# A change to a kernel

A Trainium2 kernel in raw Bass for eight cores. Each change is traced through the code before it is run; then its result is given, and at the end why.

## The inputs

From the reference program:

~~~python
kernel_name = 'mk_adj_preln_d1_adj_r2_3d3795'
_drawn_inputs = setup_inputs
def setup_inputs(seed: int=0):
    np.random.seed(seed)
    _w = jnp.asarray
    def _rec_inputs():
        import jax
        import jax.numpy as jnp
        _gk = jax.random.key(seed)
        x = -1.394e-06 + 0.9999 * jax.random.normal(jax.random.fold_in(_gk, 1), (8192, 256), jnp.float32)
        _a = jax.random.bernoulli(jax.random.fold_in(_gk, 2), 0.000488281, (8192, 8192))
        _a = jnp.logical_or(_a, jnp.swapaxes(_a, -1, -2))
        _a = jnp.logical_or(_a, jnp.eye(8192, dtype=bool))
        adj = _a.astype(jnp.int32)
        return (x, adj)
    x, adj = _rec_inputs()
    def _L0_gnn_setup():
        import jax, jax.numpy as jnp
        import numpy as np
        N = 4096
        IN_F = 256
        OUT_F = 256
        ALPHA = 0.2
        NEG_BIG = -9000000000000000.0
        key = jax.random.key(seed)
        k1, k2, k3, k4 = jax.random.split(key, 4)
        adjacency = jax.random.randint(k1, (N, N), 0, 2, dtype=jnp.int32)
        features = jax.random.normal(k2, (N, IN_F), dtype=jnp.float32)
        W = jax.random.normal(k3, (IN_F, OUT_F), dtype=jnp.float32) * (1.0 / np.sqrt(IN_F))
        attn = jax.random.normal(k4, (2 * OUT_F, 1), dtype=jnp.float32) * 0.05
        return {'adjacency': adjacency, 'features': features, 'W': W, 'attn': attn}
    _L0_gnn_all = _L0_gnn_setup()
    _L0_gnn_in = {k: v for k, v in _L0_gnn_all.items() if k in ('W', 'attn')}
    del _L0_gnn_all
    return {'x': x, 'adj': adj, 'L0_gnn_W': _L0_gnn_in['W'], 'L0_gnn_attn': _L0_gnn_in['attn']}
def setup_inputs(seed=0):
    import zlib
    import numpy as np
    out = dict(_drawn_inputs(seed))
    spreads = {}
    factors = {}
    for name, (base, spread) in spreads.items():
        noise = np.random.default_rng([zlib.crc32(name.encode()), seed]).standard_normal(out[name].shape)
        drawn = base * np.exp(spread * noise) if base else spread * noise
        out[name] = jnp.asarray(drawn.astype(out[name].dtype))
    for name, factor in factors.items():
        out[name] = (out[name] * factor).astype(out[name].dtype)
    return out
~~~

## The kernel

This version passes the check below. Parts that the changes do not touch are left out, as marked.

~~~python
import math
from contextlib import ExitStack
import numpy as np
import concourse.bass as bass
import concourse.mybir as mybir
FP32 = mybir.dt.float32
FP16 = mybir.dt.float16
BF16 = mybir.dt.bfloat16
I32 = mybir.dt.int32
ALU = mybir.AluOpType
ACT = mybir.ActivationFunctionType
AX = mybir.AxisListType
CORES = 8
PART = 128
N, F, O = 8192, 256, 256
ROWS = N // CORES
OWN = ROWS // PART
TILES = N // PART
GROUP = OWN
GROUPS = TILES // GROUP
KC = F // PART
PAIR = 2
PAIRS = TILES // PAIR
SLOPE = 0.2
LN_EPS = 1e-5
MASKED = 9e15
WEIGHT_SCALE = 64.0
VALUE_SCALE = 1024.0
SCORE_MOST = 5.9
SCORE_LEAST = -7.7
RDEN_MOST = 1.0
EDGE = 2.0 ** 96
REST_BITS = 13
X_RING, ADJ_RING, MASK_RING, WORD_RING, VALUE_RING = 2, 4, 6, 8, 3
MASK_LEAD = 4
HELD, HELD_BEFORE, HELD_BEFORE_FIRST = 5, 1, 3
BY_ACT = (2, 5) + (4,) * (GROUPS - 2)
ACT_OUTS = 4
NORM_STEPS = 2
PACK_STEPS = 3
WARM_FIRST, WARM_SECOND, WARM_THIRD = 12, 14, 8
CHUNK = 1024
CHUNKS = N // CHUNK
FOURS = TILES // 4
def build_program(nc):
    x_dram = nc.dram_tensor("x_nodes", [GROUPS, PART, GROUP, F], FP32, kind="ExternalInput").ap()
    adj_dram = nc.dram_tensor("adj_columns", [PAIRS, PART, PAIR, ROWS], I32, kind="ExternalInput").ap()
    adj_row_dram = nc.dram_tensor("adj_rows", [OWN, PART, N], I32, kind="ExternalInput").ap()
    w_dram = nc.dram_tensor("w_rows", [PART, KC, O], FP32, kind="ExternalInput").ap()
    score_dram = nc.dram_tensor("w_columns_attn", [PART, KC * F + 2 * KC], FP32, kind="ExternalInput").ap()
    out_dram = nc.dram_tensor("out_rows", [OWN, PART, O], FP32, kind="ExternalOutput").ap()
    s2_dram = nc.dram_tensor("s2_row", [TILES, PART], FP32, kind="Internal").ap()
    ctx = ExitStack()
    with ctx:
        def sb(name, shape, dt):
            return ctx.enter_context(nc.sbuf_tensor(name, shape, dt))
        def sem(name):
            return ctx.enter_context(nc.semaphore(name))
        ident = sb("ident", [PART, PART], FP32)
        ones = sb("ones", [PART, PART], FP32)
        neg_half = sb("neg_half", [PART, GROUP], FP32)
        ln_weight = sb("ln_weight", [PART, 1], FP32)
        ln_value = sb("ln_value", [PART, 1], FP32)
        w_sb = sb("w_sb", [PART, KC, O], FP32)
        score_sb = sb("score_sb", [PART, KC * F + 2 * KC], FP32)
        wT_sb = score_sb[:, 0:KC * F].rearrange("p (c f) -> p c f", c=KC)
        attn_col = score_sb[:, KC * F:].rearrange("p (c a) -> p c a", c=KC)
        wa_bc = sb("wa_bc", [PART, 2, F], FP32)
        x_own = sb("x_own", [PART, GROUP, F], FP32)
        stats = sb("stats", [PART, TILES, 6], FP32)
        mean_var = sb("mean_var", [PART, TILES, 2], FP32)
# ... lines 72 to 86 left out
        r_high = sb("r_high", [PART, OWN], FP32)
        r_word = sb("r_word", [PART, OWN], FP32)
        r_bc = sb("r_bc", [PART, ROWS], FP32)
        dot_out = sb("dot_out", [PART, GROUP, F], BF16)
        rden = sb("rden", [PART, OWN], FP32)
        mean_rows = sb("mean_rows", [PART, 2, F], FP32)
        mean_T = sb("mean_T", [PART, 2, KC * PART], FP32)
        neg_part = sb("neg_part", [PART, 2, O], FP32)
        exp_part = sb("exp_part", [PART, 2, O], FP32)
        x_plus = sb("x_plus", [PART, 2, O], FP32)
        out_rows = sb("out_rows_sb", [PART, OWN, O], FP32)
        extremes = sb("extremes", [PART, 4], FP32)
        within = sb("within", [PART, 4], FP32)
        all_within = sb("all_within", [PART, 1], FP32)
        over_any = sb("over_any", [PART, 1], I32)
        s2T = sb("s2T", [TILES, PART], FP32)
        shift = sb("shift", [PART, TILES], FP32)
        neg_max = sb("neg_max", [PART, 2], FP32)
        g_den = sb("g_den", [PART, 2], FP32)
        WORDS = {"x": X_RING * GROUP * F, "centred": 2 * GROUP * F, "adj": ADJ_RING * PAIR * ROWS,
                 "mask": MASK_RING * ROWS // 2, "word": WORD_RING * ROWS,
                 "value": VALUE_RING * GROUP * (F + 2)}
        GENERAL = TILES * F + 2 * N + 4 * CHUNK + 2 * 4 * PART
# ... lines 110 to 114 left out
        def part_of(name):
            return arena[:, start[name]:start[name] + WORDS[name]]
# ... lines 117 to 123 left out
        HIGH, REST = 0, 1
# ... lines 125 to 136 left out
        def high_half(words):
            return words.bitcast(FP16).rearrange("p (t two) -> p t two", two=2)[:, :, 1]
        def rest_half(words):
            return words.bitcast(FP16).rearrange("p (t two) -> p t two", two=2)[:, :, 0]
        acc = [ctx.enter_context(nc.psum_tensor(f"acc{t}", [PART, 512], FP32)) for t in range(OWN)]
        ps_r = [acc[0], acc[OWN // 2]]
        ps_wa = [acc[2][:, 0:F], acc[3][:, 0:F]]
        ps_within = acc[0][:, F:F + 1]
        const_ready = sem("const_ready")
        w_loaded = sem("w_loaded")
        attn_loaded = sem("attn_loaded")
        x_first = [sem(f"x_first{i}") for i in range(GROUP // 2)]
        x_loaded = [sem(f"x_loaded{i}") for i in range(X_RING)]
        adj_loaded = [sem(f"adj_loaded{i}") for i in range(ADJ_RING)]
        wa_done = sem("wa_done")
# ... lines 152 to 176 left out
        word_ready = sem("word_ready")
        word_used = sem("word_used")
        row_summed = sem("row_summed")
        rden_ready = sem("rden_ready")
        mean_rows_ready = sem("mean_rows_ready")
        mean_T_done = sem("mean_T_done")
        mean_T_ready = sem("mean_T_ready")
        h_done = sem("h_done")
        neg_ready = sem("neg_ready")
        exp_part_ready = sem("exp_part_ready")
        x_plus_ready = sem("x_plus_ready")
        out_ready = sem("out_ready")
        out_stored = sem("out_stored")
        check_step = sem("check_step")
        within_ready = sem("within_ready")
        within_summed = sem("within_summed")
# ... lines 193 to 212 left out
        g_meanT_ready = sem("g_meanT_ready")
# ... lines 214 to 219 left out
        def x_tile(j):
            return x_own[:, j, :] if j < GROUP else x_ring[:, (j // GROUP - 1) % X_RING, j % GROUP, :]
        def group_of(n):
            return slice(n * GROUP, (n + 1) * GROUP)
        def load_flag(eng):
            eng.wait_ge(over_ready, 1)
            return eng.value_load(over_any[0:1, 0:1], min_val=0, max_val=1)
        def in_general(eng, flag, hinted, general):
            eng.wait_ge(out_stored, 16 * OWN)
            name = f"general_{eng.engine.value}"
            eng.br_eq(flag, 0, on_true=name + "_end", on_false=name).branch_hint(hinted, "LikelyTaken")
            with nc.body(name, valid_engines=[eng.engine]):
                general()
                eng.br(name + "_end")
            nc.switch_bb(name + "_end")
        def act_measured(n):
            return sum(BY_ACT[:n])
        PARTS = ((0, GROUP // 2), (GROUP // 2, GROUP)) + tuple((n * GROUP, (n + 1) * GROUP) for n in range(1, GROUPS))
        PART_STARTS = {first: p for p, (first, _) in enumerate(PARTS)}
        def tiles_of(p):
            return slice(*PARTS[p])
        def last_part(n):
            return n + 1
        def chain_before(n):
            return n * NORM_STEPS + (n + 1 if n else 0) * PACK_STEPS
        def chain_normed(p):
            return p * PACK_STEPS + max(p, 1) * NORM_STEPS
        FIRST_STEPS = (GROUP - BY_ACT[0]) // 2
        VALUES_IN = ((0, 1), (2,), (3,), (4,), (5,), (6,), (7,), ())
        HIGHS_IN = ((0, 1, 2), (3,), (4,), (5,), (6,), (7,), (), ())
        ACT_MEASURED_IN = (((), (3,), (4,), (), (), (), (), ()),) \
            + (((0,), (1,), (2,), (3,), (), (), (), ()),) * (GROUPS - 1)
        MEASURED_IN = (((), (), (5,), (6, 7), (), (), (), ()),) \
            + (((4,), (5,), (6,), (7,), (), (), (), ()),) * (GROUPS - 1)
        OWN_DOTTED_BEFORE, OWN_DOTTED_AT = (4, 5), (6, 7)
        SCORED_AT, PACK_AT = 1, 2
        CENTRED_IN = ((), (), (), (0, 1), (2, 3), (4, 5), (6, 7), ())
        DOTTED_IN = ((), (), (), (), (0, 1), (2, 3), (4, 5), (6, 7))
        block = ctx.enter_context(nc.Block())
        @block.sync
        def _(sync):
            def load_x(n):
                if n - X_RING >= 1:
                    sync.wait_ge(centred_ready, (n - X_RING + 1) * GROUP)
                sync.dma_start(x_ring[:, (n - 1) % X_RING, :, :], x_dram[n]).then_inc(x_loaded[(n - 1) % X_RING], 16)
            def load_adj(m):
                if m >= ADJ_RING:
                    sync.wait_ge(mask_ready, (m - ADJ_RING + 1) * PAIR)
                sync.dma_start(adj_ring[:, m % ADJ_RING, :, :], adj_dram[m]).then_inc(adj_loaded[m % ADJ_RING], 16)
# ... lines 269 to 272 left out
            load_adj(0)
            sync.dma_start(w_sb[:, :, :], w_dram).then_inc(w_loaded, 16)
            per_group = GROUP // PAIR
            for m in range(1, PAIRS):
# ... lines 277 to 281 left out
            for t in range(OWN):
                if t == OWN - 1:
                    flag = load_flag(sync)
                sync.wait_ge(out_ready, t + 1)
                sync.dma_start(out_dram[t], out_rows[:, t, :]).then_inc(out_stored, 16)
            def general():
                for n in range(GROUPS):
                    sync.dma_start(g_feat[:, group_of(n), :], x_dram[n]).then_inc(g_x_loaded, 16)
                sync.wait_ge(g_s2T_ready, 1)
                sync.dma_start(s2_dram, s2T[:, :]).then_inc(g_s2_stored, 16)
                sync.wait_ge(g_s2_stored, 16)
                s2_row = s2_dram.rearrange("(one t) p -> one (t p)", one=1)
                sync.dma_start(g_s2, s2_row.to_broadcast([PART, N])).then_inc(g_s2_loaded, 16)
                for t in range(OWN):
                    for c in range(CHUNKS):
                        n = CHUNKS * t + c
                        if n:
                            sync.wait_ge(g_adj_read, n)
                        sync.dma_start(g_adj, adj_row_dram[t][:, c * CHUNK:(c + 1) * CHUNK]).then_inc(g_adj_loaded, 16)
                    sync.wait_ge(g_out_ready, t + 1)
                    sync.dma_start(out_dram[t], out_rows[:, 0, :]).then_inc(g_out_stored, 16)
                    sync.wait_ge(g_out_stored, 16 * t + 16)
# ... lines 304 to 319 left out
        def _(act):
            def make_mask(j):
                m = j // PAIR
                if j % PAIR == 0:
                    act.wait_ge(adj_loaded[m % ADJ_RING], 16 * (m // ADJ_RING + 1))
                if j >= MASK_RING:
                    act.wait_ge(word_ready, j - MASK_RING + 1)
                nc.scalar.activation(mask[:, j % MASK_RING, :], adj_ring[:, m % ADJ_RING, j % PAIR, :], ACT.Relu,
                                     scale=EDGE).then_inc(mask_ready, 1)
            def mean_by_act(n, k):
                if n == 0:
                    act.wait_ge(x_first[k // 2], 16)
                elif k == 0:
                    act.wait_ge(x_loaded[(n - 1) % X_RING], 16 * ((n - 1) // X_RING + 1))
                j, count = n * GROUP + k, act_measured(n) + k
                if count >= ACT_OUTS:
                    act.wait_ge(act_squares_ready, count - ACT_OUTS + 1)
                nc.scalar.activation(act_out[:, count % ACT_OUTS, :], x_tile(j), ACT.Copy, scale=-1.0 / F,
                                     accum_out=neg_mean[:, j:j + 1]).then_inc(act_mean_ready, 1)
            def squares_by_act(n, k):
                j, count = n * GROUP + k, act_measured(n) + k
                act.wait_ge(act_mean_ready, count + 1)
                nc.scalar.activation(act_out[:, count % ACT_OUTS, :], x_tile(j), ACT.Square, bias=neg_mean[:, j:j + 1],
                                     accum_out=sum_sq[:, j:j + 1]).then_inc(act_squares_ready, 1)
            def centre(n, k):
                if k < BY_ACT[n]:
                    act.wait_ge(act_mean_ready, act_measured(n) + k + 1)
                elif n == 0:
                    act.wait_ge(mean_ready, (k - BY_ACT[0]) // 2 + 1)
                elif k == BY_ACT[n]:
                    act.wait_ge(mean_ready, FIRST_STEPS + n)
                if n >= 2 and k == 0:
                    act.wait_ge(value_ready, (n - 1) * GROUP)
                j = n * GROUP + k
                nc.scalar.activation(centred[:, n % 2, k, :], x_tile(j), ACT.Relu, bias=neg_mean[:, j:j + 1]) \
                    .then_inc(centred_ready, 1)
            def exps(p):
                act.wait_ge(s2_ready, p + 1)
                nc.scalar.activation(u_all[:, tiles_of(p)], s2_all[:, tiles_of(p)], ACT.Exp,
                                     bias=ln_weight[:, 0:1], scale=1.0 - SLOPE).then_inc(exp_ready, 1)
                nc.scalar.activation(d_all[:, tiles_of(p)], s2_all[:, tiles_of(p)], ACT.Exp,
                                     bias=ln_value[:, 0:1], scale=SLOPE).then_inc(exp_ready, 1)
            def value_high(n, k):
                j = n * GROUP + k
                if j in PART_STARTS:
                    act.wait_ge(scale_ready, PART_STARTS[j] + 1)
                if n >= VALUE_RING:
                    act.wait_ge(word_used, j - VALUE_RING * GROUP + 1)
                nc.scalar.activation(values[:, n % VALUE_RING, k, HIGH, 0:F], centred[:, n % 2, k, :], ACT.Copy,
                                     scale=value_scale[:, j:j + 1]).then_inc(high_ready, 1)
            def keep_wa(a):
                act.wait_ge(wa_done, a + 1)
                nc.scalar.activation(wa_bc[:, a, :], ps_wa[a], ACT.Copy).then_inc(wa_ready, 1)
            def keep_r(half):
                rows = slice(half * ROWS // 2, (half + 1) * ROWS // 2)
                act.wait_ge(r_spread, half + 1)
                nc.scalar.activation(r_bc[:, rows], ps_r[half][:, :], ACT.Copy).then_inc(r_ready, 1)
            for k in range(BY_ACT[0]):
                mean_by_act(0, k)
# ... lines 379 to 405 left out
            for g in range(GROUPS):
                n = g + 1
                if g == GROUPS // 2:
                    hinted = act.mark_branch_hint_location()
                for k in range(GROUP):
                    j = g * GROUP + k
                    if g == 0 and k == SCORED_AT:
                        exps(1)
                    if n < GROUPS:
                        for i in ACT_MEASURED_IN[g][k]:
                            mean_by_act(n, i)
                    for i in HIGHS_IN[k]:
                        if g > 0 or k > 0:
                            value_high(g, i)
                    if n < GROUPS:
# ... lines 421 to 426 left out
                    if j + MASK_LEAD < TILES:
                        make_mask(j + MASK_LEAD)
            def mean_of(t):
                act.wait_ge(rden_ready, t + 1)
                if t >= 2:
                    act.wait_ge(mean_T_done, t - 1)
                nc.scalar.activation(mean_rows[:, t % 2, :], acc[t][:, 0:F], ACT.Copy, scale=rden[:, t:t + 1]) \
                    .then_inc(mean_rows_ready, 1)
            def elu_neg(t):
                act.wait_ge(h_done, t + 1)
                if t >= 2:
                    act.wait_ge(out_ready, t - 1)
                nc.scalar.activation(neg_part[:, t % 2, :], acc[t][:, F:F + O], ACT.Relu, scale=-1.0) \
                    .then_inc(neg_ready, 1)
            def elu_exp(t):
                act.wait_ge(neg_ready, t + 1)
                nc.scalar.activation(exp_part[:, t % 2, :], neg_part[:, t % 2, :], ACT.Exp, scale=-1.0) \
                    .then_inc(exp_part_ready, 1)
            for t in range(OWN + 1):
                if t < OWN:
                    mean_of(t)
                if t > 0:
                    elu_neg(t - 1)
                    elu_exp(t - 1)
            flag = load_flag(act)
            def general():
                act.wait_ge(g_x_loaded, 16 * GROUPS)
                act.wait_ge(g_shift_ready, 1)
                for j in range(TILES):
                    last = nc.scalar.activation(g_feat[:, j, :], g_feat[:, j, :], ACT.Relu, bias=shift[:, j:j + 1],
                                                scale=rstd[:, j:j + 1])
                last.then_inc(g_feat_ready, 1)
                for t in range(OWN):
                    act.wait_ge(g_max_ready, t + 1)
                    nc.scalar.activation(g_score, g_score, ACT.Exp, bias=neg_max[:, 1:2], accum_out=g_den[:, 0:1]) \
                        .then_inc(g_w_ready, 1)
                    act.wait_ge(g_h_done, t + 1)
                    nc.scalar.activation(neg_part[:, 0, :], acc[3][:, 0:O], ACT.Relu, scale=-1.0) \
                        .then_inc(g_neg_ready, 1)
                    act.wait_ge(g_neg_ready, t + 1)
                    nc.scalar.activation(exp_part[:, 0, :], neg_part[:, 0, :], ACT.Exp, scale=-1.0) \
                        .then_inc(g_exp_ready, 1)
            in_general(act, flag, hinted, general)
        @block.vector
        def _(dve):
            def measure(n, k):
                j = n * GROUP + k
                if n == 0 and k % 2 == 0:
                    dve.wait_ge(x_first[k // 2], 16)
                if n > 0 and k == BY_ACT[n]:
                    dve.wait_ge(x_loaded[(n - 1) % X_RING], 16 * ((n - 1) // X_RING + 1))
                nc.vector.bn_stats(stats[:, j, :], x_tile(j)).then_inc(stats_done, 1)
            def means(first, end, step):
                groups_begun = (end - 1) // GROUP + 1
                dve.wait_ge(stats_done, end - act_measured(groups_begun))
                for j in range(first, end):
                    last = nc.vector.bn_aggr(mean_var[:, j, :], stats[:, j, :])
                last.then_inc(aggregated, 1)
                dve.wait_ge(aggregated, step + 1)
                nc.vector.tensor_scalar(neg_mean[:, first:end], mean_var[:, first:end, 0], -1.0, None, ALU.mult) \
                    .then_inc(mean_ready, 1)
            def means_of_group(n):
                means(n * GROUP + BY_ACT[n], (n + 1) * GROUP, FIRST_STEPS + n - 1)
# ... lines 490 to 506 left out
            def dot(n, k, a, raw, dotted, place):
                j = n * GROUP + k
                dve.wait_ge(centred_ready, j + 1)
                nc.vector.scalar_tensor_tensor(out=dot_out[:, place, :], in0=centred[:, n % 2, k, :], scalar=1.0,
                                               in1=wa_bc[:, a, :], op0=ALU.mult, op1=ALU.mult,
                                               accum_out=raw[:, j:j + 1]).then_inc(dotted, 1)
            def dot_s2(n, k):
                if n == 0:
                    dve.wait_ge(s1_dotted, k + 1)
                else:
                    dve.wait_ge(s2_dotted, (n - 1) * GROUP + k + 1)
                dot(n, k, 1, raw_s2, s2_dotted, k)
            def finish_s2(p):
                dve.wait_ge(s2_dotted, PARTS[p][1])
                dve.wait_ge(rstd_ready, max(p, 1))
                nc.vector.tensor_tensor(s2_all[:, tiles_of(p)], raw_s2[:, tiles_of(p)], rstd[:, tiles_of(p)],
                                        ALU.mult).then_inc(s2_ready, 1)
            def cut(high, whole):
                return nc.vector.tensor_scalar(high.bitcast(I32), whole.bitcast(I32), REST_BITS, REST_BITS,
                                               ALU.logical_shift_right, ALU.logical_shift_left)
# ... lines 527 to 544 left out
            def value_rest(n, k):
                j = n * GROUP + k
                if j in PART_STARTS:
                    dve.wait_ge(chain_step, chain_normed(PART_STARTS[j]) + PACK_STEPS)
                dve.wait_ge(high_ready, j + 1)
                nc.vector.scalar_tensor_tensor(out=values[:, n % VALUE_RING, k, REST, 0:F],
                                               in0=centred[:, n % 2, k, :], scalar=value_scale[:, j:j + 1],
                                               in1=values[:, n % VALUE_RING, k, HIGH, 0:F],
                                               op0=ALU.mult, op1=ALU.subtract).then_inc(value_ready, 1)
            def weigh(j, rows=slice(0, ROWS), ready=word_ready):
                if j in PART_STARTS:
                    dve.wait_ge(u_word_ready, 2 * PART_STARTS[j] + 2)
                dve.wait_ge(mask_ready, j + 1)
                if j >= WORD_RING:
                    dve.wait_ge(word_used, j - WORD_RING + 1)
                nc.vector.scalar_tensor_tensor(out=word[:, j % WORD_RING, rows], in0=r_bc[:, rows],
                                               scalar=u_word[:, j:j + 1], in1=mask[:, j % MASK_RING, rows],
                                               op0=ALU.max, op1=ALU.min).then_inc(ready, 1)
            def dot_s1(k):
                if k == 0:
                    dve.wait_ge(wa_ready, 1)
                dot(0, k, 0, raw_s1, s1_dotted, k)
            for i in range(FIRST_STEPS):
                first = BY_ACT[0] + 2 * i
                measure(0, first)
# ... lines 570 to 578 left out
            dve.wait_ge(rstd_ready, 1)
            nc.vector.tensor_tensor(s1_own[:, :], raw_s1[:, :], rstd[:, 0:OWN], ALU.mult).then_inc(s1_ready, 1)
            dve.wait_ge(wa_ready, 2)
            dot_s2(0, 0)
# ... lines 583 to 595 left out
            def last_scores(n):
                for i in DOTTED_IN[GROUP - 1]:
                    dot_s2(n, i)
                finish_s2(last_part(n))
            for g in range(GROUPS):
# ... lines 601 to 604 left out
                for k in range(GROUP):
# ... lines 606 to 626 left out
                            pack(1)
                    if more:
                        for i in MEASURED_IN[g][k]:
                            measure(n, i)
                    for i in VALUES_IN[k]:
                        value_rest(g, i)
                    if normed:
                        for i in DOTTED_IN[k]:
                            dot_s2(n, i)
                    if more and k == GROUP - 1:
                        pack(last_part(n))
            def denominator(t):
                dve.wait_ge(row_summed, t + 1)
                nc.vector.reciprocal(rden[:, t:t + 1], acc[t][:, F:F + 1]).then_inc(rden_ready, 1)
            def keep_T(t):
                dve.wait_ge(mean_T_done, t + 1)
                if t >= 2:
                    dve.wait_ge(h_done, t - 1)
                nc.vector.tensor_copy(mean_T[:, t % 2, :], acc[t][:, 0:KC * PART]).then_inc(mean_T_ready, 1)
            def add_x(t):
                dve.wait_ge(neg_ready, t + 1)
                nc.vector.scalar_tensor_tensor(out=x_plus[:, t % 2, :], in0=acc[t][:, F:F + O], scalar=0.0,
                                               in1=x_own[:, t, :], op0=ALU.max, op1=ALU.add).then_inc(x_plus_ready, 1)
            def finish_rows(t):
                dve.wait_ge(x_plus_ready, t + 1)
                dve.wait_ge(exp_part_ready, t + 1)
                nc.vector.scalar_tensor_tensor(out=out_rows[:, t, :], in0=exp_part[:, t % 2, :], scalar=-1.0,
                                               in1=x_plus[:, t % 2, :], op0=ALU.add, op1=ALU.add).then_inc(out_ready, 1)
            def check_scores():
                nc.vector.tensor_reduce(extremes[:, 0:1], s2_all[:, :], op=ALU.max, axis=AX.X).then_inc(check_step, 1)
                nc.vector.tensor_reduce(extremes[:, 1:2], s2_all[:, :], op=ALU.min, axis=AX.X).then_inc(check_step, 1)
                nc.vector.tensor_reduce(extremes[:, 2:3], s1_own[:, :], op=ALU.min, axis=AX.X).then_inc(check_step, 1)
                dve.wait_ge(check_step, 3)
                for i, limit, op in ((0, SCORE_MOST, ALU.is_le), (1, SCORE_LEAST, ALU.is_ge),
                                     (2, -SCORE_MOST, ALU.is_ge)):
                    nc.vector.tensor_scalar(within[:, i:i + 1], extremes[:, i:i + 1], limit, None, op) \
                        .then_inc(check_step, 1)
            def check_rows():
                dve.wait_ge(rden_ready, OWN)
                nc.vector.tensor_reduce(extremes[:, 3:4], rden[:, :], op=ALU.max, axis=AX.X).then_inc(check_step, 1)
                dve.wait_ge(check_step, 7)
                nc.vector.tensor_scalar(within[:, 3:4], extremes[:, 3:4], RDEN_MOST, None, ALU.is_le) \
                    .then_inc(check_step, 1)
                dve.wait_ge(check_step, 8)
                nc.vector.tensor_reduce(all_within[:, :], within[:, :], op=ALU.min, axis=AX.X).then_inc(within_ready, 1)
            dve.wait_ge(s2_ready, len(PARTS))
            check_scores()
            for t in range(OWN):
                if t > 0:
                    keep_T(t - 1)
                if t > 1:
                    finish_rows(t - 2)
                denominator(t)
                if 0 < t < OWN - 1:
                    add_x(t - 1)
            check_rows()
            keep_T(OWN - 1)
            dve.wait_ge(within_summed, 1)
            nc.vector.tensor_scalar(over_any[:, :], ps_within, float(PART), None, ALU.is_lt).then_inc(over_ready, 1)
            add_x(OWN - 2)
            finish_rows(OWN - 2)
            flag = load_flag(dve)
            add_x(OWN - 1)
            finish_rows(OWN - 1)
            def general():
                nc.vector.tensor_tensor(shift[:, :], neg_mean[:, :], rstd[:, :], ALU.mult).then_inc(g_shift_ready, 1)
                dve.wait_ge(g_s2T_done, 1)
                nc.vector.tensor_copy(s2T[:, :], acc[1][0:TILES, 0:PART]).then_inc(g_s2T_ready, 1)
                dve.wait_ge(g_s2_loaded, 16)
                def scores(t, c):
                    n = CHUNKS * t + c
                    columns = slice(c * CHUNK, (c + 1) * CHUNK)
                    dve.wait_ge(g_adj_loaded, 16 * n + 16)
                    if n:
                        dve.wait_ge(g_step, 3 * n)
                    if c == 0 and t > 0:
                        dve.wait_ge(g_summed, FOURS * t)
                    nc.vector.tensor_scalar(g_edge, g_adj, 0.0, 0.5, ALU.is_gt, ALU.subtract).then_inc(g_adj_read, 1)
                    nc.vector.tensor_scalar(g_raw, g_s2[:, columns], s1_own[:, t:t + 1], None, ALU.add) \
                        .then_inc(g_step, 1)
                    dve.wait_ge(g_step, 3 * n + 1)
                    nc.vector.scalar_tensor_tensor(out=g_leaky, in0=g_raw, scalar=SLOPE, in1=g_raw, op0=ALU.mult,
                                                   op1=ALU.max).then_inc(g_step, 1)
                    dve.wait_ge(g_step, 3 * n + 2)
                    dve.wait_ge(g_adj_read, n + 1)
                    nc.vector.scalar_tensor_tensor(out=g_score[:, columns], in0=g_edge, scalar=2 * MASKED, in1=g_leaky,
                                                   op0=ALU.mult, op1=ALU.min).then_inc(g_step, 1)
                for t in range(OWN):
                    for c in range(CHUNKS):
                        scores(t, c)
                    dve.wait_ge(g_step, 3 * CHUNKS * (t + 1))
                    nc.vector.tensor_reduce(neg_max[:, 0:1], g_score, op=ALU.max, axis=AX.X).then_inc(g_top_ready, 1)
                    dve.wait_ge(g_top_ready, t + 1)
                    nc.vector.tensor_scalar(neg_max[:, 1:2], neg_max[:, 0:1], -1.0, None, ALU.mult) \
                        .then_inc(g_max_ready, 1)
                    for q in range(FOURS):
                        dve.wait_ge(g_wT_done, FOURS * t + q + 1)
                        if FOURS * t + q >= 2:
                            dve.wait_ge(g_summed, FOURS * t + q - 1)
                        nc.vector.tensor_copy(g_wT[:, q % 2, :], acc[1 + q % 2][:, :]).then_inc(g_wT_ready, 1)
                    dve.wait_ge(g_w_ready, t + 1)
                    nc.vector.reciprocal(g_den[:, 1:2], g_den[:, 0:1]).then_inc(g_rden_ready, 1)
                    dve.wait_ge(g_rden_ready, t + 1)
                    dve.wait_ge(g_summed, FOURS * (t + 1))
                    nc.vector.tensor_scalar(mean_rows[:, 0, :], acc[0][:, 0:F], g_den[:, 1:2], None, ALU.mult) \
                        .then_inc(g_mean_ready, 1)
                    dve.wait_ge(g_meanT_done, t + 1)
                    nc.vector.tensor_copy(mean_T[:, 0, :], acc[3][:, 0:KC * PART]).then_inc(g_meanT_ready, 1)
                    dve.wait_ge(g_neg_ready, t + 1)
                    nc.vector.scalar_tensor_tensor(out=x_plus[:, 0, :], in0=acc[3][:, 0:O], scalar=0.0,
                                                   in1=x_own[:, t, :], op0=ALU.max, op1=ALU.add).then_inc(g_xp_ready, 1)
                    dve.wait_ge(g_xp_ready, t + 1)
                    dve.wait_ge(g_exp_ready, t + 1)
                    if t > 0:
                        dve.wait_ge(g_out_stored, 16 * t)
                    nc.vector.scalar_tensor_tensor(out=out_rows[:, 0, :], in0=exp_part[:, 0, :], scalar=-1.0,
                                                   in1=x_plus[:, 0, :], op0=ALU.add, op1=ALU.add) \
                        .then_inc(g_out_ready, 1)
            in_general(dve, flag, hinted, general)
        @block.tensor
        def _(pe):
            def keep_clock_up(n):
                for _ in range(n):
                    nc.tensor.matmul(acc[OWN - 1][:, 0:PART], ones[:, :], ones[:, :], start=True, stop=True)
            pe.wait_ge(const_ready, 1)
            keep_clock_up(WARM_FIRST)
            pe.wait_ge(attn_loaded, 16)
            for a in range(2):
                for c in range(KC):
                    last = nc.tensor.matmul(ps_wa[a],
                                            attn_col[:, c, a:a + 1].to_broadcast([PART, PART]), wT_sb[:, c, :],
                                            start=(c == 0), stop=(c == KC - 1))
                last.then_inc(wa_done, 1)
            keep_clock_up(WARM_SECOND)
            pe.wait_ge(const_ready, 6)
            pe.wait_ge(r_word_ready, 2)
            for t in range(OWN):
                last = nc.tensor.transpose(ps_r[t // 4][:, t % 4 * PART:(t % 4 + 1) * PART],
                                           r_word[:, t:t + 1].to_broadcast([PART, PART]), ident[:, :])
                if t % 4 == 3:
                    last.then_inc(r_spread, 1)
            keep_clock_up(WARM_THIRD)
            def add(j, t, of=("high", "rest")):
                n, k = j // GROUP, j % GROUP
                rows = slice(t * PART, (t + 1) * PART)
# ... lines 772 to 782 left out
            for j in range(TILES - HELD):
                if j == TILES // 2:
                    hinted = pe.mark_branch_hint_location()
                if j == 0:
                    pe.wait_ge(first_half_ready, 1)
                    pe.wait_ge(high_ready, 1)
                    pe.wait_ge(chain_step, NORM_STEPS + PACK_STEPS)
                    for t in range(OWN):
                        if t == OWN // 2:
                            pe.wait_ge(word_ready, 1)
                        add(j, t, ("high",))
                else:
                    pe.wait_ge(word_ready, j + 1)
                pe.wait_ge(value_ready, j + 1)
                for t in range(OWN):
                    last = add(j, t, ("rest",) if j == 0 else ("high", "rest"))
                last.then_inc(word_used, 1)
            def transpose_means(t):
                pe.wait_ge(mean_rows_ready, t + 1)
                for c in range(KC):
                    last = nc.tensor.transpose(acc[t][:, c * PART:(c + 1) * PART],
                                               mean_rows[:, t % 2, c * PART:(c + 1) * PART], ident[:, :])
                last.then_inc(mean_T_done, 1)
            def apply_w(t):
                if t == 0:
                    pe.wait_ge(w_loaded, 16)
                pe.wait_ge(mean_T_ready, t + 1)
                for c in range(KC):
                    last = nc.tensor.matmul(acc[t][:, F:F + O], mean_T[:, t % 2, c * PART:(c + 1) * PART],
                                            w_sb[:, c, :], start=(c == 0), stop=(c == KC - 1))
                last.then_inc(h_done, 1)
            def add_held(t, first, end):
                for j in range(TILES - HELD + first, TILES - HELD + end):
                    if t == 0:
                        pe.wait_ge(word_ready, j + 1)
                        pe.wait_ge(value_ready, j + 1)
                    last = add(j, t)
                if end == HELD:
                    last.then_inc(row_summed, 1)
            add_held(0, 0, HELD)
            for t in range(1, OWN):
                before = HELD_BEFORE_FIRST if t == 1 else HELD_BEFORE
                add_held(t, 0, before)
                transpose_means(t - 1)
                add_held(t, before, HELD)
                apply_w(t - 1)
            transpose_means(OWN - 1)
            pe.wait_ge(out_ready, 1)
            pe.wait_ge(within_ready, 1)
            nc.tensor.matmul(ps_within, ones[:, :], all_within[:, :], start=True, stop=True).then_inc(within_summed, 1)
            apply_w(OWN - 1)
            flag = load_flag(pe)
            def general():
                nc.tensor.transpose(acc[1][0:TILES, 0:PART], s2_all[:, :], ident[:, :]).then_inc(g_s2T_done, 1)
                pe.wait_ge(g_s2T_ready, 1)
                pe.wait_ge(g_feat_ready, 1)
                def transpose_w(t, q):
                    if FOURS * t + q >= 2:
                        pe.wait_ge(g_wT_ready, FOURS * t + q - 1)
                    for j in range(4):
                        at = (4 * q + j) * PART
                        last = nc.tensor.transpose(acc[1 + q % 2][:, j * PART:(j + 1) * PART], g_score[:, at:at + PART],
                                                   ident[:, :])
                    last.then_inc(g_wT_done, 1)
                for t in range(OWN):
                    pe.wait_ge(g_w_ready, t + 1)
                    if t > 0:
                        pe.wait_ge(g_mean_ready, t)
                    transpose_w(t, 0)
                    for q in range(FOURS):
                        if q + 1 < FOURS:
                            transpose_w(t, q + 1)
                        pe.wait_ge(g_wT_ready, FOURS * t + q + 1)
                        for j in range(4):
                            node = 4 * q + j
                            last = nc.tensor.matmul(acc[0][:, 0:F], g_wT[:, q % 2, j * PART:(j + 1) * PART],
                                                    g_feat[:, node, :], start=(node == 0), stop=(node == TILES - 1))
                        last.then_inc(g_summed, 1)
                    pe.wait_ge(g_mean_ready, t + 1)
                    if t > 0:
                        pe.wait_ge(g_out_ready, t)
                    for c in range(KC):
                        last = nc.tensor.transpose(acc[3][:, c * PART:(c + 1) * PART],
                                                   mean_rows[:, 0, c * PART:(c + 1) * PART], ident[:, :])
                    last.then_inc(g_meanT_done, 1)
                    pe.wait_ge(g_meanT_ready, t + 1)
                    for c in range(KC):
                        last = nc.tensor.matmul(acc[3][:, 0:O], mean_T[:, 0, c * PART:(c + 1) * PART], w_sb[:, c, :],
                                                start=(c == 0), stop=(c == KC - 1))
                    last.then_inc(g_h_done, 1)
            in_general(pe, flag, hinted, general)
def kernel(x, adj, L0_gnn_W, L0_gnn_attn):
    import concourse.bacc as bacc
    from concourse.bass_utils import run_bass_kernel_spmd
# ... lines 877 to 898 left out
~~~

## The check

Each version is built for the chip and then run in the instruction-level simulator with its race detector on. The run must end, and the outputs must be finite and agree with the reference within bounds. A version can fail by a data race, a semaphore race, a deadlock, NaN or inf, wrong values, a read of memory that it has not written, or a refusal by the build. The simulator fills memory that was never written with NaN and refuses most reads of bytes that still belong to an earlier tile.

## Change 1, to the kernel above

~~~diff
--- before.py
+++ after.py
@@ -29,11 +29,15 @@
 SCORE_MOST = 5.9
 SCORE_LEAST = -7.7
 RDEN_MOST = 1.0
+W_SCALE = 2.0
+W_SQUARES_MOST, W_SQUARES_LEAST = 2.0 ** 28, 0.5
 EDGE = 2.0 ** 96
 REST_BITS = 13
 X_RING, ADJ_RING, MASK_RING, WORD_RING, VALUE_RING = 2, 4, 6, 8, 3
 MASK_LEAD = 4
 HELD, HELD_BEFORE, HELD_BEFORE_FIRST = 5, 1, 3
+W_LAG = 2
+W_HIGH_IN, W_REST_IN = 4, 5
 BY_ACT = (2, 5) + (4,) * (GROUPS - 2)
 ACT_OUTS = 4
 NORM_STEPS = 2
@@ -62,6 +66,8 @@
         ln_weight = sb("ln_weight", [PART, 1], FP32)
         ln_value = sb("ln_value", [PART, 1], FP32)
         w_sb = sb("w_sb", [PART, KC, O], FP32)
+        w_high = sb("w_high", [PART, KC, O], FP16)
+        w_rest = sb("w_rest", [PART, KC, O], FP16)
         score_sb = sb("score_sb", [PART, KC * F + 2 * KC], FP32)
         wT_sb = score_sb[:, 0:KC * F].rearrange("p (c f) -> p c f", c=KC)
         attn_col = score_sb[:, KC * F:].rearrange("p (c a) -> p c a", c=KC)
@@ -90,13 +96,15 @@
         dot_out = sb("dot_out", [PART, GROUP, F], BF16)
         rden = sb("rden", [PART, OWN], FP32)
         mean_rows = sb("mean_rows", [PART, 2, F], FP32)
-        mean_T = sb("mean_T", [PART, 2, KC * PART], FP32)
+        mean_T = sb("mean_T", [PART, KC * PART], FP32)
+        mean_high = sb("mean_high", [PART, 2, KC * PART], FP16)
+        mean_rest = sb("mean_rest", [PART, 2, KC * PART], FP16)
         neg_part = sb("neg_part", [PART, 2, O], FP32)
         exp_part = sb("exp_part", [PART, 2, O], FP32)
         x_plus = sb("x_plus", [PART, 2, O], FP32)
         out_rows = sb("out_rows_sb", [PART, OWN, O], FP32)
-        extremes = sb("extremes", [PART, 4], FP32)
-        within = sb("within", [PART, 4], FP32)
+        extremes = sb("extremes", [PART, 5], FP32)
+        within = sb("within", [PART, 6], FP32)
         all_within = sb("all_within", [PART, 1], FP32)
         over_any = sb("over_any", [PART, 1], I32)
         s2T = sb("s2T", [TILES, PART], FP32)
@@ -142,6 +150,7 @@
         ps_r = [acc[0], acc[OWN // 2]]
         ps_wa = [acc[2][:, 0:F], acc[3][:, 0:F]]
         ps_within = acc[0][:, F:F + 1]
+        ps_h = [acc[t][:, F:F + O] for t in range(OWN - 1)] + [acc[1][:, 0:O]]
         const_ready = sem("const_ready")
         w_loaded = sem("w_loaded")
         attn_loaded = sem("attn_loaded")
@@ -180,7 +189,11 @@
         rden_ready = sem("rden_ready")
         mean_rows_ready = sem("mean_rows_ready")
         mean_T_done = sem("mean_T_done")
-        mean_T_ready = sem("mean_T_ready")
+        mean_high_ready = sem("mean_high_ready")
+        mean_rest_ready = sem("mean_rest_ready")
+        w_high_ready = sem("w_high_ready")
+        w_squared = sem("w_squared")
+        w_rest_ready = sem("w_rest_ready")
         h_done = sem("h_done")
         neg_ready = sem("neg_ready")
         exp_part_ready = sem("exp_part_ready")
@@ -411,6 +424,10 @@
                     j = g * GROUP + k
                     if g == 0 and k == SCORED_AT:
                         exps(1)
+                    if g == W_HIGH_IN and k == GROUP - 1:
+                        act.wait_ge(w_loaded, 16)
+                        nc.scalar.activation(w_high[:, :, :], w_sb[:, :, :], ACT.Copy, scale=W_SCALE) \
+                            .then_inc(w_high_ready, 1)
                     if n < GROUPS:
                         for i in ACT_MEASURED_IN[g][k]:
                             mean_by_act(n, i)
@@ -432,22 +449,34 @@
                     act.wait_ge(mean_T_done, t - 1)
                 nc.scalar.activation(mean_rows[:, t % 2, :], acc[t][:, 0:F], ACT.Copy, scale=rden[:, t:t + 1]) \
                     .then_inc(mean_rows_ready, 1)
+            def keep_high(t):
+                act.wait_ge(mean_T_done, t + 1)
+                if t >= 2:
+                    act.wait_ge(h_done, t - 1)
+                nc.scalar.activation(mean_high[:, t % 2, :], acc[t][:, 0:KC * PART], ACT.Copy, scale=1.0 / W_SCALE) \
+                    .then_inc(mean_high_ready, 1)
             def elu_neg(t):
                 act.wait_ge(h_done, t + 1)
                 if t >= 2:
                     act.wait_ge(out_ready, t - 1)
-                nc.scalar.activation(neg_part[:, t % 2, :], acc[t][:, F:F + O], ACT.Relu, scale=-1.0) \
+                nc.scalar.activation(neg_part[:, t % 2, :], ps_h[t], ACT.Relu, scale=-1.0) \
                     .then_inc(neg_ready, 1)
             def elu_exp(t):
                 act.wait_ge(neg_ready, t + 1)
                 nc.scalar.activation(exp_part[:, t % 2, :], neg_part[:, t % 2, :], ACT.Exp, scale=-1.0) \
                     .then_inc(exp_part_ready, 1)
-            for t in range(OWN + 1):
-                if t < OWN:
-                    mean_of(t)
+            for t in range(OWN):
                 if t > 0:
-                    elu_neg(t - 1)
-                    elu_exp(t - 1)
+                    keep_high(t - 1)
+                mean_of(t)
+                if t >= W_LAG:
+                    elu_neg(t - W_LAG)
+                    if t == OWN - 1:
+                        keep_high(t)
+                    elu_exp(t - W_LAG)
+            for t in range(OWN - W_LAG + 1, OWN):
+                elu_neg(t)
+                elu_exp(t)
             flag = load_flag(act)
             def general():
                 act.wait_ge(g_x_loaded, 16 * GROUPS)
@@ -560,6 +589,17 @@
                 nc.vector.scalar_tensor_tensor(out=word[:, j % WORD_RING, rows], in0=r_bc[:, rows],
                                                scalar=u_word[:, j:j + 1], in1=mask[:, j % MASK_RING, rows],
                                                op0=ALU.max, op1=ALU.min).then_inc(ready, 1)
+            def square_w():
+                dve.wait_ge(w_loaded, 16)
+                nc.vector.scalar_tensor_tensor(out=w_rest[:, :, :], in0=w_sb[:, :, :], scalar=1.0, in1=w_sb[:, :, :],
+                                               op0=ALU.mult, op1=ALU.mult,
+                                               accum_out=extremes[:, 4:5]).then_inc(w_squared, 1)
+            def rest_of_w():
+                dve.wait_ge(w_squared, 1)
+                dve.wait_ge(w_high_ready, 1)
+                nc.vector.scalar_tensor_tensor(out=w_rest[:, :, :], in0=w_sb[:, :, :], scalar=W_SCALE,
+                                               in1=w_high[:, :, :], op0=ALU.mult,
+                                               op1=ALU.subtract).then_inc(w_rest_ready, 1)
             def dot_s1(k):
                 if k == 0:
                     dve.wait_ge(wa_ready, 1)
@@ -630,6 +670,10 @@
                             measure(n, i)
                     for i in VALUES_IN[k]:
                         value_rest(g, i)
+                    if g == W_REST_IN and k == 0:
+                        square_w()
+                    if g == W_REST_IN and k == 1:
+                        rest_of_w()
                     if normed:
                         for i in DOTTED_IN[k]:
                             dot_s2(n, i)
@@ -638,14 +682,16 @@
             def denominator(t):
                 dve.wait_ge(row_summed, t + 1)
                 nc.vector.reciprocal(rden[:, t:t + 1], acc[t][:, F:F + 1]).then_inc(rden_ready, 1)
-            def keep_T(t):
-                dve.wait_ge(mean_T_done, t + 1)
+            def keep_rest(t):
+                dve.wait_ge(mean_high_ready, t + 1)
                 if t >= 2:
                     dve.wait_ge(h_done, t - 1)
-                nc.vector.tensor_copy(mean_T[:, t % 2, :], acc[t][:, 0:KC * PART]).then_inc(mean_T_ready, 1)
+                nc.vector.scalar_tensor_tensor(out=mean_rest[:, t % 2, :], in0=acc[t][:, 0:KC * PART],
+                                               scalar=1.0 / W_SCALE, in1=mean_high[:, t % 2, :], op0=ALU.mult,
+                                               op1=ALU.subtract).then_inc(mean_rest_ready, 1)
             def add_x(t):
                 dve.wait_ge(neg_ready, t + 1)
-                nc.vector.scalar_tensor_tensor(out=x_plus[:, t % 2, :], in0=acc[t][:, F:F + O], scalar=0.0,
+                nc.vector.scalar_tensor_tensor(out=x_plus[:, t % 2, :], in0=ps_h[t], scalar=0.0,
                                                in1=x_own[:, t, :], op0=ALU.max, op1=ALU.add).then_inc(x_plus_ready, 1)
             def finish_rows(t):
                 dve.wait_ge(x_plus_ready, t + 1)
@@ -657,30 +703,33 @@
                 nc.vector.tensor_reduce(extremes[:, 1:2], s2_all[:, :], op=ALU.min, axis=AX.X).then_inc(check_step, 1)
                 nc.vector.tensor_reduce(extremes[:, 2:3], s1_own[:, :], op=ALU.min, axis=AX.X).then_inc(check_step, 1)
                 dve.wait_ge(check_step, 3)
-                for i, limit, op in ((0, SCORE_MOST, ALU.is_le), (1, SCORE_LEAST, ALU.is_ge),
-                                     (2, -SCORE_MOST, ALU.is_ge)):
-                    nc.vector.tensor_scalar(within[:, i:i + 1], extremes[:, i:i + 1], limit, None, op) \
+                dve.wait_ge(w_squared, 1)
+                for i, of, limit, op in ((0, 0, SCORE_MOST, ALU.is_le), (1, 1, SCORE_LEAST, ALU.is_ge),
+                                         (2, 2, -SCORE_MOST, ALU.is_ge), (4, 4, W_SQUARES_MOST, ALU.is_le),
+                                         (5, 4, W_SQUARES_LEAST, ALU.is_ge)):
+                    nc.vector.tensor_scalar(within[:, i:i + 1], extremes[:, of:of + 1], limit, None, op) \
                         .then_inc(check_step, 1)
             def check_rows():
                 dve.wait_ge(rden_ready, OWN)
                 nc.vector.tensor_reduce(extremes[:, 3:4], rden[:, :], op=ALU.max, axis=AX.X).then_inc(check_step, 1)
-                dve.wait_ge(check_step, 7)
+                dve.wait_ge(check_step, 9)
                 nc.vector.tensor_scalar(within[:, 3:4], extremes[:, 3:4], RDEN_MOST, None, ALU.is_le) \
                     .then_inc(check_step, 1)
-                dve.wait_ge(check_step, 8)
+                dve.wait_ge(check_step, 10)
                 nc.vector.tensor_reduce(all_within[:, :], within[:, :], op=ALU.min, axis=AX.X).then_inc(within_ready, 1)
             dve.wait_ge(s2_ready, len(PARTS))
             check_scores()
             for t in range(OWN):
                 if t > 0:
-                    keep_T(t - 1)
-                if t > 1:
-                    finish_rows(t - 2)
+                    keep_rest(t - 1)
                 denominator(t)
-                if 0 < t < OWN - 1:
-                    add_x(t - 1)
-            check_rows()
-            keep_T(OWN - 1)
+                if t == OWN - 1:
+                    check_rows()
+                if t >= W_LAG:
+                    add_x(t - W_LAG)
+                    if t == OWN - 1:
+                        keep_rest(t)
+                    finish_rows(t - W_LAG)
             dve.wait_ge(within_summed, 1)
             nc.vector.tensor_scalar(over_any[:, :], ps_within, float(PART), None, ALU.is_lt).then_inc(over_ready, 1)
             add_x(OWN - 2)
@@ -731,7 +780,7 @@
                     nc.vector.tensor_scalar(mean_rows[:, 0, :], acc[0][:, 0:F], g_den[:, 1:2], None, ALU.mult) \
                         .then_inc(g_mean_ready, 1)
                     dve.wait_ge(g_meanT_done, t + 1)
-                    nc.vector.tensor_copy(mean_T[:, 0, :], acc[3][:, 0:KC * PART]).then_inc(g_meanT_ready, 1)
+                    nc.vector.tensor_copy(mean_T[:, :], acc[3][:, 0:KC * PART]).then_inc(g_meanT_ready, 1)
                     dve.wait_ge(g_neg_ready, t + 1)
                     nc.vector.scalar_tensor_tensor(out=x_plus[:, 0, :], in0=acc[3][:, 0:O], scalar=0.0,
                                                    in1=x_own[:, t, :], op0=ALU.max, op1=ALU.add).then_inc(g_xp_ready, 1)
@@ -805,11 +854,18 @@
                 last.then_inc(mean_T_done, 1)
             def apply_w(t):
                 if t == 0:
-                    pe.wait_ge(w_loaded, 16)
-                pe.wait_ge(mean_T_ready, t + 1)
+                    pe.wait_ge(w_rest_ready, 1)
+                pe.wait_ge(mean_high_ready, t + 1)
                 for c in range(KC):
-                    last = nc.tensor.matmul(acc[t][:, F:F + O], mean_T[:, t % 2, c * PART:(c + 1) * PART],
-                                            w_sb[:, c, :], start=(c == 0), stop=(c == KC - 1))
+                    nc.tensor.matmul(ps_h[t], mean_high[:, t % 2, c * PART:(c + 1) * PART], w_rest[:, c, :],
+                                     start=(c == 0), stop=False)
+                for c in range(KC):
+                    nc.tensor.matmul(ps_h[t], mean_high[:, t % 2, c * PART:(c + 1) * PART], w_high[:, c, :],
+                                     start=False, stop=False)
+                pe.wait_ge(mean_rest_ready, t + 1)
+                for c in range(KC):
+                    last = nc.tensor.matmul(ps_h[t], mean_rest[:, t % 2, c * PART:(c + 1) * PART], w_high[:, c, :],
+                                            start=False, stop=(c == KC - 1))
                 last.then_inc(h_done, 1)
             def add_held(t, first, end):
                 for j in range(TILES - HELD + first, TILES - HELD + end):
@@ -821,13 +877,15 @@
                     last.then_inc(row_summed, 1)
             add_held(0, 0, HELD)
             for t in range(1, OWN):
-                before = HELD_BEFORE_FIRST if t == 1 else HELD_BEFORE
+                before = HELD_BEFORE_FIRST if t <= W_LAG else HELD_BEFORE
                 add_held(t, 0, before)
                 transpose_means(t - 1)
                 add_held(t, before, HELD)
-                apply_w(t - 1)
+                if t >= W_LAG:
+                    apply_w(t - W_LAG)
             transpose_means(OWN - 1)
-            pe.wait_ge(out_ready, 1)
+            apply_w(OWN - 2)
+            pe.wait_ge(out_ready, 2)
             pe.wait_ge(within_ready, 1)
             nc.tensor.matmul(ps_within, ones[:, :], all_within[:, :], start=True, stop=True).then_inc(within_summed, 1)
             apply_w(OWN - 1)
@@ -867,7 +925,7 @@
                     last.then_inc(g_meanT_done, 1)
                     pe.wait_ge(g_meanT_ready, t + 1)
                     for c in range(KC):
-                        last = nc.tensor.matmul(acc[3][:, 0:O], mean_T[:, 0, c * PART:(c + 1) * PART], w_sb[:, c, :],
+                        last = nc.tensor.matmul(acc[3][:, 0:O], mean_T[:, c * PART:(c + 1) * PART], w_sb[:, c, :],
                                                 start=(c == 0), stop=(c == KC - 1))
                     last.then_inc(g_h_done, 1)
             in_general(pe, flag, hinted, general)
~~~

### Trace

1. The diff, hunk by hunk:
- Constants: `W_SCALE`, the two `W_SQUARES` limits, `W_LAG = 2`, `W_HIGH_IN = 4`, `W_REST_IN = 5`.
- SBUF: `w_high`, `w_rest` (FP16), a single-slot `mean_T`, two-slot `mean_high` and `mean_rest`, `extremes` of 5 columns, `within` of 6.
- PSUM: `ps_h[t]` is `acc[t][:, F:F + O]` for t 0 to 6 and `acc[1][:, 0:O]` for t = 7.
- Semaphores: `mean_T_ready` goes; `mean_high_ready`, `mean_rest_ready`, `w_high_ready`, `w_squared`, `w_rest_ready` come.
- ACT: makes `w_high` at g = 4, k = 7; adds `keep_high`; its tail loop is rewritten with the lag.
- DVE: `square_w` and `rest_of_w` at g = 5, k = 0 and 1; `keep_rest` replaces `keep_T`; the range check and its counts change; the tail loop is reordered.
- PE: `apply_w` becomes six FP16 matmuls, runs two iterations late, and the end of the tail changes.
- General path: `mean_T` is indexed without a slot.

2. Space. `w_high` and `w_rest` take 2 * 512 * 2 = 2048 bytes. The mean buffers go from 2048 to 1024 + 1024 + 1024, so 1024 more. Columns add 12 bytes. Growth is about 3 KiB. The total cannot be formed, since some allocations are left out.

3. W preparation. `w_high` is written by ACT after `act.wait_ge(w_loaded, 16)`. `square_w` writes `w_rest` as scratch, and `rest_of_w` overwrites it after `dve.wait_ge(w_squared, 1)` and `dve.wait_ge(w_high_ready, 1)`. Can DVE at g = 5, k = 1 wait on an ACT that waits on DVE? ACT reaches g = 4, k = 7 having made mask 42 at most, which needs `word_ready` 37. DVE at g = 5, k = 0 already needs `high_ready` 41 and 42 from `VALUES_IN[0]`, and ACT produces those after the new instruction. The order closes it.

4. Operands. The stationary and moving operands of each new matmul are both FP16 in SBUF and the output is FP32 in PSUM. `keep_rest` has one PSUM tensor (`acc[t]`) and one SBUF tensor (`mean_high`), which keeps to the one-PSUM-input limit for VectorE stated in the Trainium skill, "PSUM — Partial Sum Buffer". `accum_out=extremes[:, 4:5]` is FP32. Each output is 256 columns within one bank.

5. Range check. `check_step` gets 3 reductions and then 5 comparisons, total 8. The reduction of `rden` makes 9 (`wait_ge(check_step, 9)`), and `within[:, 3:4]` makes 10 (`wait_ge(check_step, 10)`). All six columns of `within` (0, 1, 2, 4, 5, 3) are written before the minimum. W has standard deviation 1/16, so 512 squares sum to about 2 with deviation 0.125, inside 0.5 to 2^28. The new terms do not raise the flag.

6. Bank conflict in `apply_w`. Its first four matmuls wait only for `mean_high_ready`, while `keep_rest(t)` reads `acc[t][:, 0:256]` on DVE. Can PE write the same bank then? For t = 0, `apply_w(0)` runs in PE iteration 2, after `transpose_means(1)` waited for `mean_rows_ready` 2. That came from `mean_of(1)`, which waited for `rden_ready` 2. DVE raises that in `denominator(1)`, issued after `keep_rest(0)`; the skill page gives VectorE a strict FIFO queue. The middle trip, `apply_w(3)` in iteration 5, has the same chain through `denominator(4)` after `keep_rest(3)`. `apply_w(6)` follows `transpose_means(7)`, hence `denominator(7)` after `keep_rest(6)`. `apply_w(7)` writes bank `acc[1]` while `keep_rest(7)` reads bank `acc[7]`. The distance of two closes this.

7. Reuse of banks 0 and 1 at the end. Old readers of `acc[1]` are `keep_high(1)`, `keep_rest(1)`, `elu_neg(1)`, `add_x(1)`. `pe.wait_ge(out_ready, 2)` follows `finish_rows(1)`, which waited for `x_plus_ready` 2 and `exp_part_ready` 2. That covers bank 1 for `apply_w(7)` and bank 0 for `ps_within`.

8. Slots of `mean_high`. `keep_high(2)` waits for `h_done` 1, given by `apply_w(0)` in PE iteration 2, before `transpose_means(2)` in iteration 3. `keep_high(7)` waits for `h_done` 6, given by `apply_w(5)` in iteration 7. `keep_rest` has the same waits. No cycle there.

9. ACT tail by hand. The loop `for t in range(OWN)`:
- t = 0: `mean_of(0)`.
- t = 1: `keep_high(0)`, `mean_of(1)`.
- t = 2: `keep_high(1)`, `mean_of(2)`, `elu_neg(0)`, `elu_exp(0)`.
- t = 5: `keep_high(4)`, `mean_of(5)`, `elu_neg(3)`, `elu_exp(3)`.
- t = 7: `keep_high(6)`, `mean_of(7)`, `elu_neg(5)`, `keep_high(7)`, `elu_exp(5)`.
So `elu_neg` has run for rows 0 to 5 and `neg_ready` stands at 6. The second loop is `for t in range(OWN - W_LAG + 1, OWN)`, which is range(8 - 2 + 1, 8) = range(7, 8). Only t = 7 runs. Where is `elu_neg(6)`? No printed line of the tail issues it.

10. Following the missing row. `elu_neg(7)` waits for `h_done` 8 and `out_ready` 6. `out_ready` 6 comes from `finish_rows(0)` to `finish_rows(5)` in the DVE loop. `h_done` 8 comes from `apply_w(7)`, whose waits (`within_ready`, `mean_high_ready` 8, `mean_rest_ready` 8) are all met by the loops. So `elu_neg(7)` runs and raises `neg_ready` to 7. Next `elu_exp(7)` issues `act.wait_ge(neg_ready, t + 1)`, which is 8. The only increment of `neg_ready` is in `elu_neg`, and ACT has no further one before this wait. The total is 7.

11. The other engines. DVE passes `add_x(6)` on `neg_ready` 7, then `finish_rows(6)` waits for `exp_part_ready` 7, which stands at 6. Sync issues `load_flag`, then waits for `out_ready` 7 and stores nothing further. PE finishes its fast path and in `in_general` waits for `out_stored` 128, never reached. Nobody can raise `neg_ready` to 8.

12. An earlier fault? `add_x(6)` waits for the seventh increment of `neg_ready`, which only `elu_neg(7)` supplies, and it reads `acc[6]`, finished by `apply_w(6)` before `h_done` 8. `elu_neg(7)` writes slot 1 of `neg_part` after `elu_exp(5)` was used by `finish_rows(5)` (`out_ready` 6). Neither is unordered.

13. Weighing. The riskiest new access, PE writing `acc[t]` beside `keep_rest(t)`, is ordered through `rden_ready`. The skipped row 6 on ACT is certain on every schedule: ACT stops at `neg_ready` 8 with the count at 7, and DVE, sync and PE stop behind it. The forecast is a run that does not end.

Verdict before the run: it deadlocks (chance of passing: 2 in 100).

### Result

The version deadlocked.

~~~text
DeadlockException: Deadlock detected!
simulate(): machine quiescent with 7 timeline(s) still parked — deadlock:
  The program has branches, so an instruction said to be still to come may never run.
  Core 0: ACT is stuck at I-979 (Activation, kernel.py:466): neg_ready (Sem151) is 7 and must be >= 8. Everything found on this core that adds to it has run; ACT I-977 (Activation, kernel.py:462) is the last in program order.
  Core 0: SP is stuck at I-144 (DMACopy, kernel.py:299): out_ready (Sem154) is 6 and must be >= 7. DVE I-2010 (TensorScalarPtr, kernel.py:699) would add 1, but DVE is stuck at it; 1 more instruction would add to it.
  Core 0: DVE is stuck at I-2010 (TensorScalarPtr, kernel.py:699): exp_part_ready (Sem152) is 6 and must be >= 7. ACT I-979 (Activation, kernel.py:466) would add 1, but ACT is stuck at it.
  Core 0: PL is stuck at I-6322 (EventSemaphore, just after kernel.py:330): barrier_Pool_Activation_PE_DVE_SP_gather (Sem96) is 0 and must be >= 4. ACT I-6313 (Drain, just after kernel.py:496) would add 1, but comes 95 instructions after I-979, where ACT is stuck; 3 more instructions would add to it.
  Core 0: PE is stuck at I-4955 (CompareAndBranch, just before kernel.py:894): out_stored (Sem155) is 96 and must be >= 128. SP I-144 (DMACopy, kernel.py:299) would add 16, but SP is stuck at it; 1 more instruction would add to it.
~~~

## Trying a fix

Steps 9 to 11 found this. ACT I-979 is `elu_exp(7)`, parked at `neg_ready` 7 of 8 because range(7, 8) skips row 6; the `exp_part_ready` 6, `out_ready` 6 and `out_stored` 96 stalls follow. The loop must start at `OWN - W_LAG`.

~~~diff
--- before.py
+++ after.py
@@ -475,5 +475,5 @@
                         keep_high(t)
                     elu_exp(t - W_LAG)
-            for t in range(OWN - W_LAG + 1, OWN):
+            for t in range(OWN - W_LAG, OWN):
                 elu_neg(t)
                 elu_exp(t)
~~~

Rows 6 and 7 now both run, giving `neg_ready` and `exp_part_ready` 8 increments each. `elu_neg(6)` needs `h_done` 7 from `apply_w(6)` and `out_ready` 5, both supplied before anything waits on it. `add_x(6)` then reads `acc[6]` after its own row's increment. The remaining risk is a race or a value error in the FP16 split that the deadlock hid; the waits and ranges recounted show none. Chance of passing: 88 in 100.

The patched version passed the check.

The run confirms that with row 6 restored the program ends and its outputs agree with the reference; the patched version was not run on a chip. The patch cures the fault by adding the missing work, weakens no wait, and gives up neither an overlap nor any part of the change. The printed DVE and PE tails already cover rows 6 and 7, so the code shows no other place to mend.

## Why change 1 failed

The deciding rule is the counting in the code: a wait for at least a count needs that many increments, and in the failing version no engine supplies the last one. It would hang a chip too; not run. Before the change, `for t in range(OWN + 1)` with `elu_neg(t - 1)` and `elu_exp(t - 1)` covered all eight rows in one loop, so no drain range had to match a lag.

The trace in hindsight. The forecast was right, and by the true cause. Step 9 decided it by running both ACT loops, and step 10 reached the reported counts. Step 11 is false in "Sync issues `load_flag`, then waits for `out_ready` 7": `load_flag` stands under `t == OWN - 1`, and `out_ready` 7 is the wait of t = 6, so sync stops before it. Step 10 lists "`within_ready`" among the waits of `apply_w(7)`; it stands before the `ps_within` matmul, together with `out_ready` 2, which the step omits. Step 6 says that the first four matmuls of `apply_w` "wait only for `mean_high_ready`"; in `apply_w(0)` they also wait for `w_rest_ready`, which does not alter its conclusion. Step 7's list of readers of `acc[1]` leaves out `mean_of(1)` and `denominator(1)`. Step 1, which claims to go hunk by hunk, leaves out the change of `before` to `HELD_BEFORE_FIRST if t <= W_LAG`. The pass of the patched version supports the conclusions of steps 3, 4 and 6 to 8 and the counts of step 5 in the simulator, the order around `keep_rest` and the reuse of bank 1 among them. It says nothing on what step 12 says of `add_x(6)`, where `elu_neg(7)` supplies the seventh increment: in the patched version `elu_neg(6)` does.

To carry over. When a software-pipelined tail is given a new lag, list the row indices that the main loop and the drain loop together issue on each engine, and compare each semaphore's total increments with its largest wait.
